# Vision tower: token mixing, low-rank MLP, attention and ternary gated MLP

A Trainium2 kernel in raw Bass, and a series of changes to it. Each change is traced through the code, then its result is given.

The kernel handles 2048 tokens as eight chunks of 256, in two passes of four chunks, and every engine walks the same `SCHEDULE` of stages in each pass. The tensor engine writes its results into three rings of PSUM banks, `rows`, `turned` and `wide`. It adds one to a ring's `ready` when a use of a bank is filled, and the engine that empties the bank adds one to `out`; `count` and `free` turn a use's place in the schedule into the threshold to wait for. The residual stream of a chunk stays in `h[c]`, its normalised form goes through one of two `z` slots, and the gpsimd engine computes the reciprocal standard deviations. The sync engine loads `xT` and stores `h[c]`, counting the stores on `out_landed[c]`.

## The inputs

The reference program's inputs, by name, type and shape:

~~~text
x: float32 [128, 3, 64, 64]
L0_tok_W: float32 [256, 768]
L0_tok_b: float32 [256]
L0_tok_pos_emb: float32 [16, 256]
L0_attn_W_uv: float32 [256, 512]
L0_attn_W_o: float32 [256, 256]
L0_attn_rpe_in_w: float32 [1, 32]
L0_attn_rpe_hid_w: float32 [3, 32, 32]
L0_attn_rpe_ln_g: float32 [3, 32]
L0_attn_rpe_ln_b: float32 [3, 32]
L0_attn_rpe_out_w: float32 [32, 256]
L0_attn_decay_gamma: float32 [256]
L0_ffn_U1: float32 [256, 64]
L0_ffn_V1: float32 [64, 1024]
L0_ffn_b1: float32 [1024]
L0_ffn_U2: float32 [1024, 64]
L0_ffn_V2: float32 [64, 256]
L0_ffn_b2: float32 [256]
L1_attn_W_attn: float32 [256, 768]
L1_attn_b_attn: float32 [768]
L1_attn_W_proj: float32 [256, 256]
L1_attn_b_proj: float32 [256]
L1_attn_score_gain: float32 []
L1_ffn_w_gate: float32 [1024, 256]
L1_ffn_w_up: float32 [1024, 256]
L1_ffn_w_down: float32 [256, 1024]
~~~

## The kernel

This version passes the check below. Parts that the changes do not touch are left out, as marked.

~~~python
import math
from contextlib import ExitStack
import concourse.bass as bass
from concourse import mybir
from concourse.alu_op_type import AluOpType as ALU
F32 = mybir.dt.float32
BF16 = mybir.dt.bfloat16
ACT = mybir.ActivationFunctionType
AX = mybir.AxisListType
ADD_OVER_PARTITIONS = bass.bass_isa.ReduceOp.add
P = 128
IMAGES, SEQ = 128, 16
TOKENS = IMAGES * SEQ
HID = 256
CT = HID // P
PDIM = 768
PK = PDIM // P
CHUNK = 256
TT = CHUNK // P
IPT = P // SEQ
NCHUNK = TOKENS // CHUNK
GROUP = 4
PASSES = NCHUNK // GROUP
FEAT, RPE_LAYERS = 32, 3
RANK, DFF = 64, 1024
FF = DFF // P
HALF = 512
HEADS, HD = 16, 16
HPC = P // HD
EPS = 1e-5
ATT_EPS = 1e-6
LOWER = 0.99
QCLIP = 1e-5
ROUND = 1.5 * 2.0 ** 23
SCHEDULE = [(w.rstrip("0123456789").rstrip("."), int(w[-1])) for w in """
# ... lines 36 to 44 left out
BANKS = {
# ... lines 46 to 51 left out
}
class Ring:
    def __init__(self, nc, ctx, name, size):
        self.size = size
        self.bank = [ctx.enter_context(nc.psum_tensor(f"{name}{i}", [P, HALF], F32)) for i in range(size)]
        self.ready = ctx.enter_context(nc.semaphore(f"{name}_ready"))
        self.out = ctx.enter_context(nc.semaphore(f"{name}_out"))
        self.place, self.uses = {}, 0
        for stage, c in SCHEDULE:
            self.place[stage, c] = self.uses
            self.uses += BANKS.get(stage, {}).get(name, 0)
        assert self.uses % size == 0
    def at(self, stage, c, k=0):
        return self.bank[(self.place[stage, c] + k) % self.size]
    def count(self, it, stage, c, k=0):
        return it * self.uses + self.place[stage, c] + k + 1
    def free(self, it, stage, c, k=0):
        return it * self.uses + max(self.place[stage, c] + k - self.size + 1, 0)
def positions(*stages):
    return {s: n for n, s in enumerate(s for s in SCHEDULE if s[0] in stages)}
def per_image(ap):
    return ap.rearrange("p (b s) -> p b s", s=SEQ)
def vit_tower(nc, x, w_patch, pos, b_patch, w_uv, w_o, rpe_in, rpe_hid, rpe_g, rpe_b, rpe_out,
              decay, u1, v1, b1, u2, v2, b2, w_qkv, b_qk, b_v, w_proj, b_proj, gain, w_gate, w_up,
              w_down, ident, image_of, causal, index, out):
    with ExitStack() as ctx:
        def sb(name, shape, dt=F32):
            return ctx.enter_context(nc.sbuf_tensor(name, shape, dt))
        def sem(name):
            return ctx.enter_context(nc.semaphore(name))
        wp_sb = sb("wp_sb", [P, PK, HID])
        posb = sb("posb", [P, HID])
        bpatch_sb = sb("bpatch_sb", [P, HID])
# ... lines 85 to 128 left out
        xT = [sb(f"xT{i}", [P, PK, CHUNK]) for i in range(2)]
        h = [sb(f"h{i}", [P, TT, HID]) for i in range(GROUP)]
        z = [sb(f"z{i}", [P, TT, HID]) for i in range(2)]
        zT = [sb(f"zT{i}", [P, CT, CHUNK]) for i in range(GROUP)]
# ... lines 133 to 204 left out
        vec_chain = sem("vec_chain")
        out_landed = [sem(f"out_landed{i}") for i in range(GROUP)]
        NORM = positions("patch", "wo", "v2", "proj")
        TURN = positions("turn0", "turn1", "turn2", "turn3")
        BIAS = positions("turn1", "turn2")
        ORDER = {s: positions(s) for s in ("conv", "qk", "scores", "spread", "quant", "sums")}
        VEC_CHAIN_PER_PASS = 244
        def nth(it, table, stage, c, step=1):
            return (it * len(table) + table[stage, c] + 1) * step
        MLP_LOADS, QKV_LOADS = 16 * 7, 16 * 6
        def tap_vec_norm(layer, step):
            return 1 + 6 * layer + (2, 5, 6)[step]
        x_ch = x.rearrange("n p k t -> n p (k t)")
        out_ch = out.rearrange("(n t p) c -> n p t c", t=TT, p=P)
        block = ctx.enter_context(nc.Block())
        @block.sync
        def _(sp):
            def load_x(chunk, c):
                sp.dma_start(xT[c % 2][:, :, :].rearrange("p k t -> p (k t)"),
                             x_ch[bass.ds(chunk, 1), :, :].rearrange("n p f -> p (n f)")).then_inc(x_landed[c % 2], 16)
            sp.dma_start(wp_sb[:, :, :], w_patch).then_inc(wp_landed, 16)
            load_x(0, 0)
            sp.dma_start(posb[:, :], pos).then_inc(wp_landed, 16)
            sp.dma_start(bpatch_sb[:, :], b_patch).then_inc(wp_landed, 16)
            load_x(1, 1)
            sp.dma_start(wuv_sb[:, :, :], w_uv).then_inc(mix_landed, 16)
            sp.dma_start(wo_sb[:, :, :], w_o).then_inc(mix_landed, 16)
            def one_pass(it, last):
                for stage, c in SCHEDULE:
                    if stage == "patch" and c < 2:
                        sp.wait_ge(rows.ready, rows.count(it, "patch", c))
                        load_x(it * GROUP + c + 2, c)
                    elif stage == "patch" and not last:
                        sp.wait_ge(rows.ready, rows.count(it, "patch", c))
                        load_x(it * GROUP + c + 2, c)
                    elif stage == "qk":
                        sp.wait_ge(blocks_cleared, 1)
                        sp.wait_ge(wide.out, wide.count(it, "qk", c, 1))
                        if c:
                            sp.wait_ge(wide.ready, wide.count(it, "scores", c - 1))
                        for g in range(HPC):
                            p = slice(g * HD, (g + 1) * HD)
                            sp.dma_start(q_blocks[p, :, g, :], qT[c % 2][p, :, :]).then_inc(q_landed, 16)
                    elif stage == "spread":
                        sp.wait_ge(blocks_cleared, 2)
                        sp.wait_ge(rows.out, rows.count(it, "spread", c))
                        if c:
                            sp.wait_ge(turned.ready, turned.count(it, "av", c - 1))
                        for b in range(IPT):
                            p = slice(b * SEQ, (b + 1) * SEQ)
                            sp.dma_start(att_blocks[p, :, b, :], att[c % 2][p, :, :]).then_inc(att_landed, 16)
                    elif stage == "down":
                        sp.wait_ge(rows.out, rows.count(it, "down", c))
                        sp.dma_start(out_ch[bass.ds(it * GROUP + c, 1), :, :, :].rearrange("n p t c -> p (n t) c"),
                                     h[c][:, :, :]).then_inc(out_landed[c], 16)
            with sp.Fori(0, PASSES - 1) as it:
                one_pass(it, last=False)
            one_pass(PASSES - 1, last=True)
            for c in range(GROUP):
                sp.wait_ge(out_landed[c], 16 * PASSES)
        @block.gpsimd
        def _(pool):
            pool.memset(half_pow[:, :], -0.5).then_inc(cleared, 1)
            pool.memset(round_sb[:, :], ROUND).then_inc(cleared, 1)
            pool.memset(eps_sb[:, :], EPS).then_inc(cleared, 1)
            for i in range(2):
                pool.wait_ge(cleared, 3 + i)
                pool.memset(low[i][RANK:RANK + 1, :], 1.0).then_inc(cleared, 1)
            for layer in range(RPE_LAYERS):
                pool.wait_ge(cleared, 5)
                pool.wait_ge(tap_vec, tap_vec_norm(layer, 0))
                pool.tensor_tensor(rve[:, :], rmv[:, 1:2], eps_sb[0:SEQ, 0:1], ALU.add).then_inc(tap_pool, 1)
                pool.wait_ge(tap_pool, 2 * layer + 1)
                pool.tensor_tensor(rrstd[:, :], rve[:, :], half_pow[0:SEQ, 0:1], ALU.pow).then_inc(tap_pool, 1)
            for i in range(2):
                for e in range(2):
                    pool.memset(k_par[e][i][:, :, :], 0.0).then_inc(cleared, 1)
                    pool.memset(v_par[e][i][:, :, :], 0.0).then_inc(cleared, 1)
            with pool.Fori(0, PASSES) as it:
                for stage, c in SCHEDULE:
                    if (stage, c) in NORM:
                        pool.wait_ge(var_ready, nth(it, NORM, stage, c))
                        pool.tensor_tensor(ve[c][:, :], mv[c][:, :, 1], eps_sb[:, :], ALU.add).then_inc(var_eps, 1)
                        pool.wait_ge(var_eps, nth(it, NORM, stage, c))
                        pool.tensor_tensor(rstd[c][:, :], ve[c][:, :], half_pow[:, :], ALU.pow).then_inc(rstd_ready, 1)
                    elif stage in ("turn1", "turn2"):
                        pool.wait_ge(z_ready, nth(it, TURN, stage, c))
                        if stage == "turn1":
                            pool.wait_ge(mlp_landed, MLP_LOADS)
                        else:
                            pool.wait_ge(qkv_landed, QKV_LOADS)
                        bias = b2_sb if stage == "turn1" else bproj_sb
                        pool.tensor_tensor(h[c][:, :, :], h[c][:, :, :],
                                           bias[:, None, :].to_broadcast([P, TT, HID]), ALU.add).then_inc(biased, 1)
                    elif stage == "ternary":
                        with pool.If(it < 1):
                            pool.wait_ge(tern_abs, 3)
                            pool.partition_all_reduce(wtot[:, :], wsum[:, :], P, ADD_OVER_PARTITIONS).then_inc(tern_sum, 1)
                            pool.wait_ge(tern_done, 3)
                            pool.memset(q_blocks[:, :, :, :], 0.0).then_inc(blocks_cleared, 1)
                            pool.memset(att_blocks[:, :, :, :], 0.0).then_inc(blocks_cleared, 1)
        @block.scalar
        def _(act):
            for dst, src in ((index_sb[:, :], index), (rin_sb[:, :], rpe_in), (id_sb[:, :], ident),
                             (rg_sb[:, :, :], rpe_g), (rb_sb[:, :, :], rpe_b), (rhid_sb[:, :, :], rpe_hid),
                             (rout_sb[:, :], rpe_out), (decay_sb[:, :], decay)):
                act.dma_start(dst, src).then_inc(small_landed, 16)
            for dst, src in ((u1_sb[:, :, :], u1), (v1_sb[0:RANK, :], v1), (v1_sb[RANK:RANK + 1, :], b1),
                             (u2_sb[:, :, :], u2), (v2_sb[0:RANK, :], v2), (v2_sb[RANK:2 * RANK, :], v2),
                             (b2_sb[:, :], b2)):
                act.dma_start(dst, src).then_inc(mlp_landed, 16)
            for name in ("gate", "up", "down"):
                act.dma_start(raw[name], tern_src[name]).then_inc(raw_landed, 16)
            for dst, src in ((wqkv_sb[:, :, :], w_qkv), (bqk_sb[:, :], b_qk), (bv_sb[:, :], b_v),
                             (wproj_sb[:, :, :], w_proj), (bproj_sb[:, :], b_proj), (gain_sb[:, :], gain)):
                act.dma_start(dst, src).then_inc(qkv_landed, 16)
            for dst, src in ((image_sb[:, :], image_of), (causal_sb[:, :], causal)):
                act.dma_start(dst, src).then_inc(mix_landed, 16)
            act.wait_ge(small_landed, 16 * 8)
            act.activation(decay_sb[:, :], decay_sb[:, :], ACT.Exp, scale=-1.0).then_inc(tap_act, 1)
            act.wait_ge(tap_vec, 1)
            act.activation(rh[:, :], rh[:, :], ACT.Silu).then_inc(tap_act, 1)
            for layer in range(RPE_LAYERS):
                act.wait_ge(tap_pe, 2 * layer + 2)
                act.activation(rh[:, :], wide.bank[1][0:SEQ, 0:FEAT], ACT.Silu).then_inc(tap_act, 1)
            def wide_out(it, stage, c, k, dst, func, **how):
                act.wait_ge(wide.ready, wide.count(it, stage, c, k))
                act.activation(dst, wide.at(stage, c, k)[:, :], func, **how).then_inc(wide.out, 1)
            def turned_out(it, stage, c, k, dst, src):
                act.wait_ge(turned.ready, turned.count(it, stage, c, k))
                act.activation(dst, src, ACT.Copy).then_inc(turned.out, 1)
            with act.Fori(0, PASSES) as it:
                for stage, c in SCHEDULE:
                    b = c % 2
# ... lines 339 to 360 left out
                    elif stage == "qk":
                        act.wait_ge(qkv_landed, QKV_LOADS)
                        for n, (dst, first) in enumerate(((kT[b], CT), (qT[b], 0))):
                            act.wait_ge(wide.ready, wide.count(it, stage, c, n))
                            for ct in range(CT):
                                ins = act.activation(dst[:, ct, :], wide.at(stage, c, n)[:, ct * CHUNK:(ct + 1) * CHUNK],
                                                     ACT.Identity, bias=bqk_sb[:, first + ct:first + ct + 1])
                            ins.then_inc(wide.out, 1)
                    elif stage == "scores":
                        act.wait_ge(wide.ready, wide.count(it, stage, c))
                        s = wide.at(stage, c)[:, :]
                        a = att[b][:, :, :].rearrange("p a b -> p (a b)")
# ... lines 373 to 385 left out
                    elif stage == "gate":
                        if ORDER["quant"]["quant", c]:
                            act.wait_ge(quantised, it * GROUP + ORDER["quant"]["quant", c])
                        for t in range(TT):
                            for n in range(2):
                                wide_out(it, stage, c, 2 * t + n, gated[:, t, n * HALF:(n + 1) * HALF], ACT.Silu,
                                         scale=qs[b][:, 2, t:t + 1])
                    elif stage == "quant":
                        act.wait_ge(cleared, 5)
                        act.wait_ge(scale_ready, nth(it, ORDER["quant"], "quant", c))
                        for t in range(TT):
                            ins = act.activation(gated[:, t, :], gated[:, t, :], ACT.Identity,
                                                 scale=qs[b][:, 8, t:t + 1], bias=round_sb[:, :])
                        ins.then_inc(scaled, 1)
                    elif stage == "turn4":
                        for t in range(TT):
                            turned_out(it, stage, c, t, gated_qT[b][:, t, :, :].rearrange("p a b -> p (a b)"),
                                       turned.at(stage, c, t)[:, :].bitcast(BF16))
        @block.tensor
        def _(pe):
            pe.wait_ge(small_landed, 16 * 8)
            for layer in range(RPE_LAYERS):
                pe.wait_ge(tap_vec, tap_vec_norm(layer, 1))
                pe.transpose(wide.bank[0][0:FEAT, 0:SEQ], rz[:, :], id_sb[0:SEQ, 0:SEQ]).then_inc(tap_pe, 1)
                pe.wait_ge(tap_vec, tap_vec_norm(layer, 2))
                pe.matmul(wide.bank[1][0:SEQ, 0:FEAT], rhT[:, :], rhid_sb[:, layer, :], start=True, stop=True).then_inc(tap_pe, 1)
            pe.wait_ge(tap_act, 2 + RPE_LAYERS)
            pe.transpose(wide.bank[0][0:FEAT, 0:SEQ], rh[:, :], id_sb[0:SEQ, 0:SEQ]).then_inc(tap_pe, 1)
            pe.wait_ge(tap_vec, tap_vec_norm(RPE_LAYERS - 1, 2) + 1)
            for ct in range(CT):
                ins = pe.matmul(wide.bank[1][:, ct * SEQ:(ct + 1) * SEQ], rout_sb[:, ct * P:(ct + 1) * P], rhT[:, :],
                                start=True, stop=True)
            ins.then_inc(tap_pe, 1)
            pe.wait_ge(tap_vec, tap_vec_norm(RPE_LAYERS - 1, 2) + 2)
            def row_tiles(it, stage, c, lhsT, rhs, kt):
                pe.wait_ge(rows.out, rows.free(it, stage, c))
                for t in range(TT):
                    for k in range(kt):
                        ins = pe.matmul(rows.at(stage, c)[:, t * HID:(t + 1) * HID], lhsT(k, t), rhs(k),
                                        start=(k == 0), stop=(k == kt - 1))
                ins.then_inc(rows.ready, 1)
            def turn(it, stage, c, k, blocks, identity):
                pe.wait_ge(turned.out, turned.free(it, stage, c, k))
                for dst, src in blocks:
                    ins = pe.transpose(dst, src, identity[:, :])
                ins.then_inc(turned.ready, 1)
            def columns(it, stage, c, k, weights, src, first):
                pe.wait_ge(wide.out, wide.free(it, stage, c, k))
                for n in range(CT):
                    for ct in range(CT):
                        ins = pe.matmul(wide.at(stage, c, k)[:, n * CHUNK:(n + 1) * CHUNK],
                                        weights[:, ct, first + n * P:first + (n + 1) * P], src[:, ct, :],
                                        start=(ct == 0), stop=(ct == CT - 1))
                ins.then_inc(wide.ready, 1)
            def tok(t):
                return slice(t * P, (t + 1) * P)
            with pe.Fori(0, PASSES) as it:
                for stage, c in SCHEDULE:
                    b = c % 2
                    if stage == "patch":
                        pe.wait_ge(wp_landed, 48)
                        pe.wait_ge(x_landed[b], it * (16 * GROUP // 2) + 16 * (c // 2 + 1))
                        row_tiles(it, stage, c, lambda k, t: xT[b][:, k, tok(t)], lambda k: wp_sb[:, k, :], PK)
                    elif stage in ("turn0", "turn1", "turn2"):
# ... lines 450 to 461 left out
                    elif stage == "u1":
                        pe.wait_ge(mlp_landed, MLP_LOADS)
                        pe.wait_ge(turned.out, turned.count(it, "turn1", c))
                        for ct in range(CT):
                            ins = pe.matmul(turned.at(stage, c)[0:RANK, 0:CHUNK], u1_sb[:, ct, :], zT[c][:, ct, :],
                                            start=(ct == 0), stop=(ct == CT - 1))
                        ins.then_inc(turned.ready, 1)
                    elif stage == "ffn":
                        pe.wait_ge(turned.out, turned.count(it, "u1", c))
                        def inner(j):
                            pe.wait_ge(wide.out, wide.free(it, "ffn", c, j))
                            for n in range(2):
                                f = 2 * j + n
                                ins = pe.matmul(wide.at("ffn", c, j)[:, n * CHUNK:(n + 1) * CHUNK], v1_sb[:, f * P:(f + 1) * P],
                                                low[b][:, :], start=True, stop=True)
                            ins.then_inc(wide.ready, 1)
                        def outer(j):
                            pe.wait_ge(wide.out, wide.count(it, "ffn", c, j))
                            for n in range(2):
                                f = 2 * j + n
                                ins = pe.matmul(turned.at("ffn", c)[n * RANK:(n + 1) * RANK, 0:CHUNK], u2_sb[:, f, :], hid[:, f, :],
                                                start=(j == 0), stop=(j == FF // 2 - 1))
                            return ins
# ... lines 485 to 490 left out
                        outer(2)
                        outer(3).then_inc(turned.ready, 1)
                    elif stage == "v2":
                        pe.wait_ge(turned.out, turned.count(it, "ffn", c))
# ... lines 495 to 502 left out
                    elif stage == "scores":
# ... lines 504 to 506 left out
                        for t in range(TT):
                            for ct in range(CT):
                                for e in range(2):
                                    for j in range(4):
                                        image = t * IPT + 2 * j + e
                                        ins = pe.matmul(wide.at(stage, c)[32 * j:32 * j + 32, t * HID + ct * P:t * HID + (ct + 1) * P],
                                                        k_par[e][b][:, ct, t * P + 32 * j:t * P + 32 * j + 32],
                                                        q_blocks[:, ct, :, image * SEQ:(image + 1) * SEQ],
                                                        start=(e == 0), stop=(e == 1))
                        ins.then_inc(wide.ready, 1)
                    elif stage == "sums":
                        pe.wait_ge(wide.out, wide.count(it, "scores", c))
                        pe.wait_ge(rows.out, rows.free(it, stage, c))
                        n = 0
                        for src in (s_abs[b], att[b]):
                            if src is att[b]:
                                pe.wait_ge(powered, nth(it, ORDER["sums"], "sums", c))
                            for t in range(TT):
                                for ct in range(CT):
                                    ins = pe.matmul(rows.at(stage, c)[:, n * IPT:(n + 1) * IPT], src[:, t, ct * P:(ct + 1) * P],
                                                    image_sb[:, :], start=True, stop=True)
                                    n += 1
                        ins.then_inc(rows.ready, 1)
                    elif stage == "spread":
                        pe.wait_ge(inv_ready, nth(it, ORDER["sums"], "sums", c))
                        pe.wait_ge(rows.out, rows.free(it, stage, c))
                        for n in range(TT * CT):
                            ins = pe.transpose(rows.at(stage, c)[:, n * P:(n + 1) * P],
                                               s_abs[b][:, n // CT, (n % CT) * P:(n % CT + 1) * P], id_sb[:, :])
                        ins.then_inc(rows.ready, 1)
                    elif stage == "av":
                        pe.wait_ge(att_landed, nth(it, ORDER["spread"], "spread", c, 16 * IPT))
                        pe.wait_ge(rows.out, rows.count(it, "vv", c))
                        pe.wait_ge(turned.out, turned.free(it, stage, c))
                        for t in range(TT):
                            for ct in range(CT):
                                for e in range(2):
                                    for j in range(4):
                                        head = ct * HPC + 2 * j + e
                                        ins = pe.matmul(turned.at(stage, c)[32 * j:32 * j + 32, ct * CHUNK + t * P:ct * CHUNK + (t + 1) * P],
                                                        v_par[e][b][:, t, ct * P + 32 * j:ct * P + 32 * j + 32],
                                                        att_blocks[:, t, :, head * SEQ:(head + 1) * SEQ],
                                                        start=(e == 0), stop=(e == 1))
                        ins.then_inc(turned.ready, 1)
                    elif stage == "proj":
                        pe.wait_ge(turned.out, turned.count(it, "av", c))
# ... lines 553 to 558 left out
                    elif stage == "gate":
                        pe.wait_ge(tern_done, 3)
                        pe.wait_ge(turned.out, turned.count(it, "turn3", c))
                        for t in range(TT):
                            for n in range(2):
                                for ring, w in ((wide, wg_q), (rows, wu_q)):
                                    pe.wait_ge(ring.out, ring.free(it, stage, c, 2 * t + n))
                                    for ct in range(CT):
                                        ins = pe.matmul(ring.at(stage, c, 2 * t + n)[:, :], xqT[b][:, ct, tok(t)],
                                                        w[:, ct, n * HALF:(n + 1) * HALF], start=(ct == 0), stop=(ct == CT - 1))
                                    ins.then_inc(ring.ready, 1)
                    elif stage == "turn4":
                        pe.wait_ge(quantised, nth(it, ORDER["quant"], "quant", c))
                        for t in range(TT):
                            bank = turned.at(stage, c, t)[:, :].bitcast(BF16)
                            turn(it, stage, c, t, [(bank[:, f * P:(f + 1) * P], gated_q[:, t, f * P:(f + 1) * P])
                                                   for f in range(FF)], id_bf)
                    elif stage == "down":
                        pe.wait_ge(turned.out, turned.count(it, "turn4", c, TT - 1))
                        row_tiles(it, stage, c, lambda k, t: gated_qT[b][:, t, k, :], lambda k: wd_q[:, k, :], FF)
        @block.vector
        def _(vec):
            vec.wait_ge(small_landed, 16 * 8)
            vec.tensor_scalar(rh[:, :], rin_sb[:, :], index_sb[:, :], None, ALU.mult).then_inc(tap_vec, 1)
            done = 1
            def tap(ins):
                nonlocal done
                done += 1
                ins.then_inc(tap_vec, 1)
            def tap_settled():
                vec.wait_ge(tap_vec, done)
            for layer in range(RPE_LAYERS):
                vec.wait_ge(tap_act, 2 + layer)
                tap(vec.bn_stats(rstats[:, :], rh[:, :]))
                tap_settled()
                tap(vec.bn_aggr(rmv[:, :], rstats[:, :]))
                assert done == tap_vec_norm(layer, 0)
                tap_settled()
# ... lines 597 to 622 left out
            tap(vec.tensor_copy(id_bf[:, :], id_sb[:, :]))
            vec.wait_ge(wp_landed, 48)
            tap(vec.tensor_tensor(posb[:, :], posb[:, :], bpatch_sb[:, :], ALU.add))
            tap_settled()
            chain = 0
            def link(ins):
                nonlocal chain
                chain += 1
                ins.then_inc(vec_chain, 1)
            def settled(it, behind=0):
                vec.wait_ge(vec_chain, it * VEC_CHAIN_PER_PASS + chain - behind)
            def moments(it, c):
                for t in range(TT):
                    link(vec.bn_stats(stats[c][:, t, :], h[c][:, t, :]))
                settled(it)
                vec.nop(nofuse=True)
                for t in range(TT):
                    ins = vec.bn_aggr(mv[c][:, t, :], stats[c][:, t, :])
                ins.then_inc(var_ready, 1)
            def add_rows(it, stage, c, other):
                vec.wait_ge(rows.ready, rows.count(it, stage, c))
                vec.tensor_tensor(h[c][:, :, :], rows.at(stage, c)[:, :].rearrange("p (a b) -> p a b", a=TT), other,
                                  ALU.add).then_inc(rows.out, 1)
                vec.wait_ge(rows.out, rows.count(it, stage, c))
                if stage != "down":
                    moments(it, c)
            norm_of = {"turn0": "patch", "turn1": "wo", "turn2": "v2", "turn3": "proj"}
            with vec.Fori(0, PASSES) as it:
                for stage, c in SCHEDULE:
                    b = c % 2
                    if stage == "patch":
                        vec.wait_ge(out_landed[c], it * 16)
                        add_rows(it, stage, c, posb[:, None, :].to_broadcast([P, TT, HID]))
                    elif stage == "wo":
                        add_rows(it, stage, c, h[c][:, :, :])
                    elif stage in ("v2", "proj"):
                        turn_stage = "turn1" if stage == "v2" else "turn2"
                        vec.wait_ge(biased, nth(it, BIAS, turn_stage, c))
                        add_rows(it, stage, c, h[c][:, :, :])
                    elif stage in norm_of:
                        slot = TURN[stage, c] % 2
                        last = [s for s, n in TURN.items() if n == TURN[stage, c] - 2]
                        vec.wait_ge(turned.ready, turned.count(it, *last[0]) if last else it * turned.uses)
                        vec.wait_ge(rstd_ready, nth(it, NORM, norm_of[stage], c))
                        for t in range(TT):
                            ins = vec.tensor_scalar(z[slot][:, t, :], h[c][:, t, :], mv[c][:, t, 0:1], rstd[c][:, t:t + 1],
                                                    ALU.subtract, ALU.mult)
                            if stage == "turn3":
                                link(ins)
                        if stage != "turn3":
                            ins.then_inc(z_ready, 1)
                            continue
                        settled(it)
                        m, inv, g_scale, u_scale, q_scale = (qs[b][:, i, :] for i in range(5))
                        link(vec.tensor_reduce(m, z[slot][:, :, :], AX.X, ALU.max, apply_absolute_value=True))
                        settled(it)
                        link(vec.tensor_scalar(m, m, QCLIP, None, ALU.max))
                        settled(it)
                        link(vec.reciprocal(inv, m))
# ... lines 682 to 691 left out
                    elif stage == "conv":
                        vec.wait_ge(wide.out, wide.count(it, "uv", c, 0))
                        for lag in range(SEQ):
                            for ct in range(CT):
                                src, dst = per_image(v[b][:, ct, :]), per_image(o[b][:, ct, :])
                                tap_ = taps[:, ct, lag:lag + 1]
                                if lag == 0:
                                    link(vec.tensor_scalar(o[b][:, ct, :], v[b][:, ct, :], tap_, None, ALU.mult))
                                else:
                                    settled(it, 1)
                                    link(vec.scalar_tensor_tensor(dst[:, :, lag:], src[:, :, 0:SEQ - lag], tap_, dst[:, :, lag:],
# ... lines 703 to 706 left out
                    elif stage == "ternary":
                        with vec.If(it < 1):
                            vec.wait_ge(tern_sum, 1)
                            vec.tensor_scalar(wmean[:, :], wtot[:, :], 1.0 / (HID * DFF), QCLIP, ALU.mult, ALU.max).then_inc(tern_vec, 1)
                            vec.wait_ge(tern_vec, 1)
                            vec.reciprocal(winv[:, :], wmean[:, :]).then_inc(tern_vec, 1)
                            vec.wait_ge(tern_vec, 2)
                            for n, name in enumerate(("gate", "up", "down")):
                                w = raw[name]
                                vec.tensor_scalar(w, w, winv[:, n:n + 1], 1.0, ALU.mult, ALU.min).then_inc(tern_vec, 1)
                                vec.wait_ge(tern_vec, 3 + 2 * n)
                                vec.tensor_scalar(w, w, -1.0, ROUND, ALU.max, ALU.add).then_inc(tern_vec, 1)
                                vec.wait_ge(tern_vec, 4 + 2 * n)
                                vec.tensor_scalar(tern[name], w, ROUND, None, ALU.subtract).then_inc(tern_done, 1)
# ... lines 721 to 732 left out
                    elif stage == "vv":
                        vec.wait_ge(rows.ready, rows.count(it, stage, c))
                        vals = rows.at(stage, c)[:, :].rearrange("p (t j e d) -> p t j e d", t=TT, e=2, d=HD)
                        bias = bv_sb[:, None, :].to_broadcast([P, TT, HID]).rearrange("p t (j e d) -> p t j e d", e=2, d=HD)
# ... lines 737 to 744 left out
                    elif stage == "sums":
                        vec.wait_ge(rows.ready, rows.count(it, stage, c))
                        w = TT * CT * IPT
                        mad, sq, total, inv = (den[b][:, i, :] for i in range(4))
# ... lines 749 to 761 left out
                    elif stage == "spread":
                        vec.wait_ge(rows.ready, rows.count(it, stage, c))
                        a = att[b][:, :, :].rearrange("p a b -> p (a b)")
                        vec.tensor_tensor(a, a, rows.at(stage, c)[:, :], ALU.mult).then_inc(rows.out, 1)
                    elif stage == "gate":
                        for t in range(TT):
                            for n in range(2):
                                g = gated[:, t, n * HALF:(n + 1) * HALF]
                                vec.wait_ge(wide.out, wide.count(it, stage, c, 2 * t + n))
                                vec.wait_ge(rows.ready, rows.count(it, stage, c, 2 * t + n))
                                vec.tensor_tensor(g, g, rows.at(stage, c, 2 * t + n)[:, :], ALU.mult).then_inc(rows.out, 1)
                    elif stage == "quant":
# ... lines 774 to 789 left out
                    elif stage == "down":
                        vec.wait_ge(rows.ready, rows.count(it, stage, c))
                        for t in range(TT):
                            ins = vec.scalar_tensor_tensor(h[c][:, t, :], rows.at(stage, c)[:, t * HID:(t + 1) * HID],
# ... lines 794 to 796 left out
def kernel(x, L0_tok_W, L0_tok_b, L0_tok_pos_emb, L0_attn_W_uv, L0_attn_W_o, L0_attn_rpe_in_w,
# ... lines 798 to 804 left out
    def tiles(w):
        w = np.asarray(w)
        return np.ascontiguousarray(w.reshape(-1, P, w.shape[1]).transpose(1, 0, 2))
    def on_rows(vec, n=P):
        vec = np.asarray(vec)
        return np.ascontiguousarray(np.broadcast_to(vec[None], (n,) + vec.shape))
    def on_channels(vec):
        return np.ascontiguousarray(np.asarray(vec).reshape(-1, P).T)
# ... lines 813 to 818 left out
    data = {
        "x": patches,
        "w_patch": tiles(np.asarray(L0_tok_W).T),
        "pos": np.ascontiguousarray(np.tile(np.asarray(L0_tok_pos_emb), (IPT, 1))),
# ... lines 823 to 852 left out
    args = {n: nc.dram_tensor(f"in_{n}", a.shape, mybir.dt.from_np(a.dtype), kind="ExternalInput").ap()
            for n, a in data.items()}
    out = nc.dram_tensor("out", (TOKENS, HID), F32, kind="ExternalOutput").ap()
# ... lines 856 to 859 left out
~~~

## The check

Each version is built for the chip and then run in the instruction-level simulator with its race detector on. The run must end, and the outputs must be finite and agree with the reference within bounds. A version can fail by a data race (a PSUM bank conflict among them), a semaphore race, a deadlock, NaN or inf, wrong values, a read of memory that it has not written, or a refusal by the build. The simulator fills memory that was never written with NaN and refuses most reads of bytes that still belong to an earlier tile.

## Change 1, to the kernel above

~~~diff
--- before.py
+++ after.py
@@ -578,6 +578,7 @@
                         row_tiles(it, stage, c, lambda k, t: gated_qT[b][:, t, k, :], lambda k: wd_q[:, k, :], FF)
         @block.vector
         def _(vec):
+            vec.sem_inc(rows.out, 1)
             vec.wait_ge(small_landed, 16 * 8)
             vec.tensor_scalar(rh[:, :], rin_sb[:, :], index_sb[:, :], None, ALU.mult).then_inc(tap_vec, 1)
             done = 1
~~~

The change adds one increment of `rows.out` at the start of the vector block and leaves every count that is waited for on it as it was. Two things are to be checked: whether a tensor-engine wait for `rows.free` still implies that the bank's previous reader has finished, and whether a wait for `rows.count` on `rows.out` still implies that the vector instruction it names has completed.

For use number u of the ring, counted from 0 and at least size - 1 uses into its pass, `free` asks for u - size + 1 increments of `rows.out`, one for each of the uses 0 to u - size. One increment now stands for no reader, so that number can be reached while use u - size, the bank's previous tenant, is still being read. This wait is broken, but only after a full round of the ring.

`count` asks for u + 1. In `add_rows` the add writes `h[c][:, :, :]` and ends in `.then_inc(rows.out, 1)`; then come `vec.wait_ge(rows.out, rows.count(it, stage, c))` and the `bn_stats` that read `h[c][:, t, :]`. Take chunk 0's `patch` in the first pass, at place u. The u earlier readers and the extra increment make u + 1 before its own add has completed, so the wait passes at once.

The Trainium skill's page on VectorE says that the pipeline drain does not make such a read-after-write safe. `bn_stats` reads `h[0]` unordered against the add. This fault is met first, because it needs no round of the ring.

Verdict: it fails with a data race.

Result: the version failed with a data race.

~~~text
RaceCondition: Single-core race (core 0)
READ(h0) without proper synchronization with prior op WRITE(h0) which is DVE instruction #35, but this READ is only synchronized with DVE instructions through #34.
Prior Instruction I-2405 : DVE TensorTensor wait:S[rows_ready]>=R[DVE_tmp_2402] out=[dt.float32@h0_set:[[512, 128], [1, 512]]] in=[dt.float32@rows0_set:[[512, 128], [1, 512]], dt.float32@posb_set:[[256, 128], [0, 2], [1, 256]]] op=AluOpType.add  update:S[rows_out]++1
Current Instruction I-2407 : DVE BNStats wait:S[rows_out]>=R[DVE_tmp_2402] out=[dt.float32@stats0_set:[[12, 128], [1, 6]]] in=[dt.float32@h0_set:[[512, 128], [1, 256]]]  update:S[vec_chain]++1
~~~

## Change 2, to the kernel above

~~~diff
--- before.py
+++ after.py
@@ -64,9 +64,9 @@
     def at(self, stage, c, k=0):
         return self.bank[(self.place[stage, c] + k) % self.size]
     def count(self, it, stage, c, k=0):
-        return it * self.uses + self.place[stage, c] + k + 1
+        return it * self.uses + self.place[stage, c] + k + 2
     def free(self, it, stage, c, k=0):
-        return it * self.uses + max(self.place[stage, c] + k - self.size + 1, 0)
+        return it * self.uses + max(self.place[stage, c] + k - self.size + 1, 0) + 1
 def positions(*stages):
     return {s: n for n, s in enumerate(s for s in SCHEDULE if s[0] in stages)}
 def per_image(ap):
@@ -222,6 +222,8 @@
             def load_x(chunk, c):
                 sp.dma_start(xT[c % 2][:, :, :].rearrange("p k t -> p (k t)"),
                              x_ch[bass.ds(chunk, 1), :, :].rearrange("n p f -> p (n f)")).then_inc(x_landed[c % 2], 16)
+            for c in range(GROUP):
+                sp.sem_inc(out_landed[c], 1)
             sp.dma_start(wp_sb[:, :, :], w_patch).then_inc(wp_landed, 16)
             load_x(0, 0)
             sp.dma_start(posb[:, :], pos).then_inc(wp_landed, 16)
@@ -261,7 +263,7 @@
                 one_pass(it, last=False)
             one_pass(PASSES - 1, last=True)
             for c in range(GROUP):
-                sp.wait_ge(out_landed[c], 16 * PASSES)
+                sp.wait_ge(out_landed[c], 16 * PASSES + 1)
         @block.gpsimd
         def _(pool):
             pool.memset(half_pow[:, :], -0.5).then_inc(cleared, 1)
@@ -320,6 +322,8 @@
                 act.dma_start(dst, src).then_inc(qkv_landed, 16)
             for dst, src in ((image_sb[:, :], image_of), (causal_sb[:, :], causal)):
                 act.dma_start(dst, src).then_inc(mix_landed, 16)
+            for ring in (turned, wide):
+                act.sem_inc(ring.out, 1)
             act.wait_ge(small_landed, 16 * 8)
             act.activation(decay_sb[:, :], decay_sb[:, :], ACT.Exp, scale=-1.0).then_inc(tap_act, 1)
             act.wait_ge(tap_vec, 1)
@@ -403,6 +407,8 @@
                                        turned.at(stage, c, t)[:, :].bitcast(BF16))
         @block.tensor
         def _(pe):
+            for ring in (rows, turned, wide):
+                pe.sem_inc(ring.ready, 1)
             pe.wait_ge(small_landed, 16 * 8)
             for layer in range(RPE_LAYERS):
                 pe.wait_ge(tap_vec, tap_vec_norm(layer, 1))
@@ -578,6 +584,7 @@
                         row_tiles(it, stage, c, lambda k, t: gated_qT[b][:, t, k, :], lambda k: wd_q[:, k, :], FF)
         @block.vector
         def _(vec):
+            vec.sem_inc(rows.out, 1)
             vec.wait_ge(small_landed, 16 * 8)
             vec.tensor_scalar(rh[:, :], rin_sb[:, :], index_sb[:, :], None, ALU.mult).then_inc(tap_vec, 1)
             done = 1
@@ -651,7 +658,7 @@
                 for stage, c in SCHEDULE:
                     b = c % 2
                     if stage == "patch":
-                        vec.wait_ge(out_landed[c], it * 16)
+                        vec.wait_ge(out_landed[c], it * 16 + 1)
                         add_rows(it, stage, c, posb[:, None, :].to_broadcast([P, TT, HID]))
                     elif stage == "wo":
                         add_rows(it, stage, c, h[c][:, :, :])
@@ -662,7 +669,7 @@
                     elif stage in norm_of:
                         slot = TURN[stage, c] % 2
                         last = [s for s, n in TURN.items() if n == TURN[stage, c] - 2]
-                        vec.wait_ge(turned.ready, turned.count(it, *last[0]) if last else it * turned.uses)
+                        vec.wait_ge(turned.ready, turned.count(it, *last[0]) if last else it * turned.uses + 1)
                         vec.wait_ge(rstd_ready, nth(it, NORM, norm_of[stage], c))
                         for t in range(TT):
                             ins = vec.tensor_scalar(z[slot][:, t, :], h[c][:, t, :], mv[c][:, t, 0:1], rstd[c][:, t:t + 1],
~~~

The change starts the rings' `ready` and `out` semaphores and each `out_landed` one higher, and raises `count`, `free` and three written-out thresholds by one. Two things are to be checked: whether every wait on these semaphores takes its threshold from `count`, `free` or an edited line, and whether each semaphore receives its extra increment exactly once, from an engine that can issue it before any wait needs it.

The printed ring waits take their thresholds from `count` or `free`, except `it * turned.uses`, which is now `it * turned.uses + 1`. `out_landed` is waited for twice, now with `it * 16 + 1` and `16 * PASSES + 1`. Start and threshold both rise by one, so each wait passes after the same number of real increments. For `out_landed[c]`, `it * 16 + 1` still needs all 16 increments of every one of `it` stores. The Trainium skill's DMA page gives the rule that such a semaphore must be 0 at its first DMA use and be waited for in multiples of 16; the offset departs from that rule, but by this count it admits no partial store.

The extra increments are ten: three `ready`, three `out` and four `out_landed`. All stand outside the `Fori` loops, so each is issued once. The tensor and vector engines issue theirs first in their blocks, the sync engine before its first load, and the scalar engine after `dma_start` calls alone.

No wait precedes any of them on its engine. `free` is now at least 1, and the increment that it needs depends on no tensor instruction, so no circle forms.

Verdict: it passes the check.

Result: the version passed the check.

## Change 3, on top of change 2

~~~diff
--- before.py
+++ after.py
@@ -669,7 +669,7 @@
                     elif stage in norm_of:
                         slot = TURN[stage, c] % 2
                         last = [s for s, n in TURN.items() if n == TURN[stage, c] - 2]
-                        vec.wait_ge(turned.ready, turned.count(it, *last[0]) if last else it * turned.uses + 1)
+                        vec.wait_ge(turned.ready, turned.count(it, *last[0]) if last else it * turned.uses)
                         vec.wait_ge(rstd_ready, nth(it, NORM, norm_of[stage], c))
                         for t in range(TT):
                             ins = vec.tensor_scalar(z[slot][:, t, :], h[c][:, t, :], mv[c][:, t, 0:1], rstd[c][:, t:t + 1],
~~~

The change lowers by one the `turned.ready` threshold that the vector engine waits for when no earlier turn of the pass used the `z` slot. Two things are to be checked: whether `it * turned.uses`, with the semaphore started at one, still covers the previous pass's last transposes out of `z[slot]`, and whether the first pass needs nothing from this wait.

`turned.ready` starts at 1 and gains `turned.uses` per pass. The threshold `it * turned.uses` is therefore met with one real increment of the earlier passes missing, that of the last use in pass `it - 1`. A chunk's `gate` needs its `turn3`, and its `turn4` needs the gated values quantised, so a chunk's last use of the ring is `turn4` with k = 1. That use transposes `gated_q`, not `z`.

The vector engine is in fact further on. Before pass `it` it has run `down` for all four chunks of the previous pass, each behind `vec.wait_ge(rows.ready, rows.count(it, stage, c))`. On the tensor queue a chunk's `down` follows all its `turned` uses, and the Trainium skill's TensorE page says that matmuls complete in program order. Every transpose out of `z[slot]` has completed.

The branch is taken for the first two entries of `TURN`. In the first pass the threshold is 0 and the wait passes. Neither slot has had a reader, since the printed prologue transposes read `rz` and `rh`; the inputs wait on `rstd_ready`.

Verdict: it passes the check.

Result: the version passed the check.
